# A change to a kernel

A Trainium2 kernel in raw Bass. Each change is traced through the code before it is run; then its result is given, and at the end why.

## The inputs

From the reference program:

~~~python
kernel_name = 'mk_gnn_ffn_d1_gnn_r32_d41fe6'
~~~

The reference program's inputs, by name, type and shape:

~~~text
x: float32 [96, 1024]
src: int32 [1536]
dst: int32 [1536]
edge_type_5: int32 [1536]
L0_gnn_edge_type_weights: float32 [4]
L0_gnn_wq: float32 [1024, 1024]
L0_gnn_bq: float32 [1024]
L0_gnn_wk: float32 [1024, 1024]
L0_gnn_bk: float32 [1024]
L0_gnn_wv: float32 [1024, 1024]
L0_gnn_bv: float32 [1024]
L0_gnn_wiq: float32 [1024, 1024]
L0_gnn_biq: float32 [1024]
L0_gnn_wik: float32 [1024, 1024]
L0_gnn_bik: float32 [1024]
L0_gnn_wiv: float32 [1024, 1024]
L0_gnn_biv: float32 [1024]
L0_gnn_wo: float32 [1024, 1024]
L0_gnn_bo: float32 [1024]
L0_ffn_W1: float32 [8, 1024, 128]
L0_ffn_b1: float32 [8, 128]
L0_ffn_W2: float32 [8, 128, 1024]
L0_ffn_b2: float32 [8, 1024]
L0_ffn_Wr: float32 [1024, 8]
L0_ffn_br: float32 [8]
~~~

## The kernel

This version passes the check below.

~~~python
from contextlib import ExitStack
import concourse.bass as bass
from concourse import mybir
ALU = mybir.AluOpType
ACT = mybir.ActivationFunctionType
F32 = mybir.dt.float32
F32R = mybir.dt.float32r
BF16 = mybir.dt.bfloat16
I32 = mybir.dt.int32
AX_X = mybir.AxisListType.X
P = 128
N = 96
D = 1024
KT = D // P
HEADS = 16
HD = D // HEADS
EDGES = 1536
EC = EDGES // P
EXPERTS = 8
TYPES = 4
EPS = 1e-5
SCALE = 1.0 / HD ** 0.5
ABSENT = -1.0e30
WQ, WK, WIQ, WIK, WV, WIV, WO, W1, W2 = range(9)
MATS = 9
STATIONARY = (WQ, WIQ, WIK)
HALF_FIRST = (WK, WV, WIV, W1)
PER = 2
HALF = D // 2
KG = KT // 2
CPM = 4
CHUNKS = MATS * CPM
ORDER = [(m, i) for m in (WQ, WK) for i in range(CPM)]
ORDER += [(WIQ, 0), (WV, 0), (WIQ, 1), (WIK, 0), (WV, 1), (WIK, 1), (WIQ, 2), (WV, 2), (WIQ, 3), (WIK, 2), (WV, 3), (WIK, 3)]
ORDER += [(m, i) for m in (WIV, WO, W1, W2) for i in range(CPM)]
WHOLE = [c for c in range(CHUNKS) if ORDER[c][0] in STATIONARY]
SPLIT = [c for c in range(CHUNKS) if ORDER[c][0] not in STATIONARY]
DIGIT = 16
RING = 8
PARTS = 5
WARM = 8
WARM_2 = 4
WARM_LN = 10
ACC = 3
def gnn_ffn_kernel(nc, xT, x, weights, cols, edge_cols, edge_rows, type_weights, bo, b1, br, b2, out):
    ctx = ExitStack()
    with ctx:
        def sb(name, shape, dt=F32):
            return ctx.enter_context(nc.sbuf_tensor(name, shape, dt))
        def bank(name):
            return ctx.enter_context(nc.psum_tensor(name, [P, 512], F32))
        def sem(name):
            return ctx.enter_context(nc.semaphore(name))
        ring = sb("ring", [P, RING, KG, HALF])
        w_hi = sb("w_hi", [P, PARTS, KG, HALF], F32R)
        w_lo = sb("w_lo", [P, PARTS, KG, HALF], F32R)
        xc = sb("xc", [P, KT, N])
        q = sb("q", [P, KT, N])
        k = sb("k", [P, KT, N])
        q2 = sb("q2", [P, KT, N])
        k2 = sb("k2", [P, KT, N])
        x_sb, sq = q2, k2
        v = xc
        ao = k
        xnT = q
        a_hi = sb("a_hi", [P, KT, N], F32R)
        a_lo = sb("a_lo", [P, KT, N], F32R)
        g_hi = sb("g_hi", [P, KT, N], F32R)
        g_lo = sb("g_lo", [P, KT, N], F32R)
        v2n = sb("v2n", [N, HEADS, HD])
        nat = v2n[:, :, :].rearrange("p h d -> p (h d)")
        prob = sb("prob", [P, 4, 4, N])
        probT = sb("probT", [P, 4, 4, N])
        x1_all = sb("x1_all", [P, D])
        x1 = x1_all[0:N, :]
        hid_all = sb("hid_all", [P, D])
        hid = hid_all[0:N, :]
        res = v2n[:, :, :].rearrange("p h d -> p (h d)")
        x1_sq = [t[0:N, :, :].rearrange("p t n -> p (t n)")[:, 0:HALF] for t in (q2, k2)]
        b1_all = sb("b1_all", [P, D])
        b1_sb = b1_all[0:N, :]
        x1_sum = sb("x1_sum", [N, 2])
        x1_mean = sb("x1_mean", [N, 1])
        x1_var = sb("x1_var", [N, 2])
        part = sb("part", [P, 2, N])
        rstd = sb("rstd", [P, N])
        rscr_n = sb("rscr_n", [N, 2])
        rstd_n = sb("rstd_n", [N, 2])
        rdiag = sb("rdiag", [N, N])
        cols_sb = sb("cols_sb", [P, 6 + EXPERTS, 8])
        bias = cols_sb[:, 0:6, :]
        wr = cols_sb[:, 6:14, :]
        b2_sb = prob[0:EXPERTS, :, :, :].rearrange("p g h n -> p (g h n)")[:, 0:D]
        br_sb = sb("br_sb", [N, EXPERTS])
        ident = sb("ident", [P, P])
        mean_w = sb("mean_w", [P, P])
        ones = sb("ones", [N, P])
        mhalf = sb("mhalf", [N, 1])
        ecol = sb("ecol", [P, 3, EC], I32)
        ecol_f = sb("ecol_f", [P, 3, EC])
        erow = probT[0:2, :, :, :].rearrange("p g h n -> p (g h n)").bitcast(I32)
        erow_b = v2n[0:2, :, :].rearrange("p h d -> p (h d)").bitcast(BF16)[:, 0:EDGES]
        key_w = sb("key_w", [2, P], BF16)
        key_w_i = sb("key_w_i", [2, P], I32)
        keys = prob[:, :, :, :].rearrange("p g h n -> p (g h n)")
        key_col = sb("key_col", [P, EC])
        weight_of_col = sb("weight_of_col", [P, EC])
        later = x1_all[:, 0:P]
        same = k2[:, :, :].rearrange("p t n -> p (t n)").bitcast(BF16)
        dup = sb("dup", [P, 2, EC])
        code = sb("code", [P, EC])
        iota_i = x1_all[:, P:P + N].bitcast(I32)
        iota_f = x1_all[:, P + N:P + 2 * N]
        src_hot = k2[:, :, :].rearrange("p t n -> p (t n)").bitcast(BF16)[:, 0:EC * N].rearrange("p (c n) -> p c n", c=EC)
        dst_hot = hid_all[:, :].bitcast(BF16)[:, 0:EC * N].rearrange("p (c n) -> p c n", c=EC)
        cell = sb("cell", [N, N])
        digit_i = sb("digit_i", [N, N], I32)
        cell_t = sb("cell_t", [N, N])
        mask = sb("mask", [N, N])
        tw = sb("tw", [N, 4, TYPES])
        smax = sb("smax", [N, 4, 4])
        ssum = sb("ssum", [N, 4, 4])
        sinv = sb("sinv", [N, 4, 4])
        logit = sb("logit", [N, EXPERTS])
        top = sb("top", [N, 8])
        ntop = sb("ntop", [N, 1])
        gate = sb("gate", [N, EXPERTS])
        gsum = sb("gsum", [N, 2])
        gateT = sb("gateT", [EXPERTS, N])
        warm = b1_all[:, 0:256].bitcast(BF16)
        acc = [bank(f"acc{i}") for i in range(ACC)]
        aux = [bank(f"aux{i}") for i in range(4)]
        stat = bank("stat")
        w_landed = [sem(f"w_landed{i}") for i in range(RING)]
        x_landed = sem("x_landed")
        xn_landed = sem("xn_landed")
        cols_landed = sem("cols_landed")
        edges_landed = sem("edges_landed")
        rows_landed = sem("rows_landed")
        small_landed = sem("small_landed")
        b2_landed = sem("b2_landed")
        const_done = sem("const_done")
        warm_ready = sem("warm_ready")
        chunk_done = sem("chunk_done")
        evac = sem("evac")
        hi_done = sem("hi_done")
        lo_done = sem("lo_done")
        part_ready = sem("part_ready")
        mean_done = sem("mean_done")
        centered = sem("centered")
        squared = sem("squared")
        sq_ready = sem("sq_ready")
        var_done = sem("var_done")
        var_out = sem("var_out")
        rstd_n_ready = sem("rstd_n_ready")
        rdiag_ready = sem("rdiag_ready")
        rstd_done = sem("rstd_done")
        xb_ready = sem("xb_ready")
        step = sem("step")
        pool_step = sem("pool_step")
        act_step = sem("act_step")
        rows_ready = sem("rows_ready")
        keys_done = sem("keys_done")
        keys_out = sem("keys_out")
        codes_ready = sem("codes_ready")
        src_ready = sem("src_ready")
        dst_ready = sem("dst_ready")
        cells_done = sem("cells_done")
        tw_ready = sem("tw_ready")
        scores_done = sem("scores_done")
        scores_out = sem("scores_out")
        prob_ready = sem("prob_ready")
        exped = sem("exped")
        prob_normed = sem("prob_normed")
        probT_done = sem("probT_done")
        probT_out = sem("probT_out")
        xc_hi = sem("xc_hi")
        xc_lo = sem("xc_lo")
        k_nat = sem("k_nat")
        kT_done = sem("kT_done")
        k_ready = sem("k_ready")
        v_nat = sem("v_nat")
        vT_done = sem("vT_done")
        v_ready = sem("v_ready")
        v_hi = sem("v_hi")
        v_lo = sem("v_lo")
        v2n_out = sem("v2n_out")
        heads_done = sem("heads_done")
        ao_ready = sem("ao_ready")
        ao_hi = sem("ao_hi")
        ao_lo = sem("ao_lo")
        x1_ready = sem("x1_ready")
        x1_centered = sem("x1_centered")
        x1_squared = sem("x1_squared")
        xnT_done = sem("xnT_done")
        xn_hi = sem("xn_hi")
        xnT_out = sem("xnT_out")
        xn_lo = sem("xn_lo")
        logits_done = sem("logits_done")
        logits_ready = sem("logits_ready")
        gate_exped = sem("gate_exped")
        gate_ready = sem("gate_ready")
        gateT_done = sem("gateT_done")
        gateT_out = sem("gateT_out")
        hid_ready = sem("hid_ready")
        gelu_done = sem("gelu_done")
        weighed = sem("weighed")
        hidT_done = sem("hidT_done")
        hid_hi = sem("hid_hi")
        hid_lo = sem("hid_lo")
        res_ready = sem("res_ready")
        stored = sem("stored")
        block = ctx.enter_context(nc.Block())
        def half(t, p):
            return t[:, PER * p:PER * (p + 1), :]
        def quad(t, i):
            return t[:, KG * i:KG * (i + 1), :]
        def cut(t, i):
            return t[:, HALF * i:HALF * (i + 1)]
        def quad_psum(b):
            return b[:, 0:KG * N].rearrange("p (t n) -> p t n", t=KG)
        nat_bank = {(WK, 0): acc[1], (WK, 1): acc[2], (WV, 0): stat, (WV, 1): stat, (WIV, 0): acc[0],
                    (WIV, 1): acc[1], (WO, 0): acc[2], (WO, 1): stat, (W1, 0): acc[0], (W1, 1): acc[1],
                    (W2, 0): acc[2], (W2, 1): stat}
        W2_QUARTERS = ((stat, 0, HALF // 2), (acc[0], HALF // 2, HALF))
        def chunk_of(c):
            m, i = ORDER[c]
            return (m, i % 2, i // 2) if m in HALF_FIRST else (m, i // 2, i % 2)
        def parts_of(c):
            return SPLIT.index(c) % PARTS
        def acc_of(c):
            return acc[WHOLE.index(c) % ACC]
        def landed(engine, c):
            engine.wait_ge(w_landed[c % RING], 16 * (c // RING + 1))
        @block.sync
        def _(sp):
            sp.dma_start(x_sb[:, :, :], xT).then_inc(x_landed, 16)
            for c in range(CHUNKS):
                if c >= RING:
                    old = c - RING
                    if old in SPLIT:
                        sp.wait_ge(lo_done, SPLIT.index(old) + 1)
                    else:
                        sp.wait_ge(chunk_done, old + 1)
                sp.dma_start(ring[:, c % RING], weights[c]).then_inc(w_landed[c % RING], 16)
            for i in range(3):
                sp.wait_ge(res_ready, i + 1)
                lo, hi = (0, HALF, 3 * HALF // 2, D)[i:i + 2]
                sp.dma_start(out[:, lo:hi], res[:, lo:hi]).then_inc(stored, 16)
            sp.wait_ge(stored, 16 * 3)
        @block.gpsimd
        def _(pool):
            pool.memset(warm[:, :], 0.0).then_inc(warm_ready, 1)
            pool.memset(mean_w[:, :], 1.0 / D).then_inc(const_done, 1)
            pool.memset(ones[:, :], 1.0).then_inc(const_done, 1)
            pool.memset(mhalf[:, :], -0.5).then_inc(const_done, 1)
            for c in range(EC):
                last = pool.memset(weight_of_col[:, c:c + 1], 2.0 * DIGIT ** c)
            last.then_inc(const_done, 1)
            pool.memset(ident[:, :], 0.0).then_inc(pool_step, 1)
            pool.memset(later[:, :], 1.0).then_inc(pool_step, 1)
            pool.wait_ge(pool_step, 2)
            pool.affine_select(out=ident[:, :], in_=ident[:, :], compare_op=ALU.not_equal, fill=1.0, base=0,
                               pattern=[[-1, P]], channel_multiplier=1).then_inc(const_done, 1)
            pool.affine_select(out=later[:, :], in_=later[:, :], compare_op=ALU.is_gt, fill=0.0, base=0,
                               pattern=[[1, P]], channel_multiplier=-1).then_inc(const_done, 1)
            pool.iota(iota_i[:, :], pattern=[[1, N]], base=0, channel_multiplier=0).then_inc(pool_step, 1)
            pool.iota(key_w_i[:, :], pattern=[[0, P]], base=N, channel_multiplier=1 - N).then_inc(pool_step, 1)
            pool.wait_ge(pool_step, 4)
            pool.tensor_copy(key_w[:, :], key_w_i[:, :]).then_inc(const_done, 1)
            pool.tensor_copy(iota_f[:, :], iota_i[:, :]).then_inc(const_done, 1)
            pool.wait_ge(const_done, 8)
            pool.wait_ge(var_out, 1)
            pool.tensor_tensor(rstd_n[:, 0:1], rscr_n[:, 0:1], mhalf[:, :], ALU.pow).then_inc(rstd_n_ready, 1)
            pool.wait_ge(codes_ready, 1)
            for c in range(EC):
                last = pool.tensor_scalar(dst_hot[:, c], iota_f[:, :], ecol_f[:, 1, c:c + 1], code[:, c:c + 1],
                                          ALU.is_equal, ALU.mult)
            last.then_inc(dst_ready, 1)
            pool.wait_ge(xn_landed, 32)
            pool.tensor_tensor(x1[:, :], x1[:, :], hid[:, :], ALU.add).then_inc(xb_ready, 1)
            pool.wait_ge(var_out, 2)
            pool.tensor_tensor(rstd_n[:, 1:2], rscr_n[:, 1:2], mhalf[:, :], ALU.pow).then_inc(rstd_n_ready, 1)
        @block.scalar
        def _(act):
            act.dma_start(cols_sb[:, :, :], cols).then_inc(cols_landed, 16)
            act.dma_start(ecol[:, :, :], edge_cols).then_inc(edges_landed, 16)
            act.dma_start(erow[:, :], edge_rows).then_inc(rows_landed, 16)
            act.dma_start(tw[:, 0, :], type_weights.to_broadcast([N, TYPES])).then_inc(small_landed, 16)
            act.dma_start(br_sb[:, :], br.to_broadcast([N, EXPERTS])).then_inc(small_landed, 16)
            act.wait_ge(centered, 2)
            act.activation(sq[:, :, :], xc[:, :, :], ACT.Square).then_inc(squared, 1)
            act.copy(g_hi[:, :, :], xc[:, :, :]).then_inc(xc_hi, 1)
            for i in range(3):
                act.wait_ge(keys_done, i + 1)
                act.copy(keys[:, 512 * i:512 * (i + 1)], aux[i][:, :]).then_inc(keys_out, 1)
            def split_hi(c):
                landed(act, c)
                if SPLIT.index(c) >= PARTS:
                    act.wait_ge(chunk_done, SPLIT[SPLIT.index(c) - PARTS] + 1)
                act.copy(w_hi[:, parts_of(c)], ring[:, c % RING]).then_inc(hi_done, 1)
            def natural_out(m, h, done):
                act.wait_ge(chunk_done, ORDER.index((m, 2 * h + 1)) + 1)
                act.activation(cut(nat, h), nat_bank[m, h][0:N, :], ACT.Copy, scale=rstd_n[:, 0:1]).then_inc(done, 1)
            for c in range(4, 8):
                split_hi(c)
            act.wait_ge(rstd_n_ready, 1)
            natural_out(WK, 0, k_nat)
            act.wait_ge(small_landed, 32)
            act.activation(tw[:, 1, :], tw[:, 0, :], ACT.Abs).then_inc(act_step, 1)
            act.wait_ge(act_step, 1)
            act.activation(tw[:, 2, :], tw[:, 1, :], ACT.Exp, scale=-1.0).then_inc(act_step, 1)
            act.wait_ge(act_step, 2)
            act.activation(tw[:, 3, :], tw[:, 2, :], ACT.Ln, bias=1.0).then_inc(tw_ready, 1)
            split_hi(9)
            natural_out(WK, 1, k_nat)
            def softmax_exp(g):
                act.wait_ge(prob_ready, g + 1)
                for i in range(4):
                    last = act.activation(prob[0:N, g, i], prob[0:N, g, i], ACT.Exp, bias=smax[:, g, i:i + 1],
                                          accum_out=ssum[:, g, i:i + 1])
                last.then_inc(exped, 1)
            def gelu(i):
                act.wait_ge(hid_ready, i + 1)
                act.activation(cut(hid, i), cut(hid, i), ACT.Gelu).then_inc(gelu_done, 1)
                act.wait_ge(gelu_done, i + 1)
                act.wait_ge(gate_ready, 1)
                for e in range(4 * i, 4 * i + 4):
                    units = hid[:, P * e:P * (e + 1)]
                    last = act.activation(units, units, ACT.Copy, scale=gate[:, e:e + 1])
                last.then_inc(weighed, 1)
            def hidden_hi(i):
                act.wait_ge(hidT_done, i + 1)
                act.copy(quad(g_hi, i), quad_psum(aux[i])).then_inc(hid_hi, 1)
            def probT_copy(g):
                act.wait_ge(probT_done, g + 1)
                act.copy(probT[0:N, g], aux[g][0:N, 0:4 * N].rearrange("p (h n) -> p h n", h=4)).then_inc(probT_out, 1)
            def v2n_copy(i):
                act.wait_ge(chunk_done, 22 + 2 * i)
                act.copy(v2n[:, 8 * i:8 * i + 8], nat_bank[WIV, i][0:N, :].rearrange("p (h d) -> p h d", h=8))\
                    .then_inc(v2n_out, 1)
            def attention_hi(i):
                act.wait_ge(ao_ready, i + 1)
                act.copy(quad(a_hi, i), quad(ao, i)).then_inc(ao_hi, 1)
            def value_hi(i):
                act.wait_ge(v_ready, i + 1)
                act.copy(quad(a_hi, i), quad(v, i)).then_inc(v_hi, 1)
            split_hi(12)
            split_hi(15)
            act.wait_ge(kT_done, 2)
            natural_out(WV, 0, v_nat)
            value_hi(0)
            softmax_exp(0)
            softmax_exp(1)
            split_hi(18)
            split_hi(20)
            split_hi(21)
            natural_out(WV, 1, v_nat)
            split_hi(22)
            value_hi(1)
            split_hi(23)
            act.wait_ge(cells_done, 1)
            act.dma_start(x1[:, :], x).then_inc(xn_landed, 16)
            act.dma_start(hid[:, :], bo.to_broadcast([N, D])).then_inc(xn_landed, 16)
            act.dma_start(b1_sb[:, :], b1.to_broadcast([N, D])).then_inc(small_landed, 16)
            probT_copy(0)
            probT_copy(1)
            softmax_exp(2)
            v2n_copy(0)
            softmax_exp(3)
            split_hi(24)
            attention_hi(0)
            split_hi(25)
            probT_copy(2)
            probT_copy(3)
            v2n_copy(1)
            split_hi(26)
            act.dma_start(b2_sb, b2).then_inc(b2_landed, 16)
            split_hi(27)
            attention_hi(1)
            for c in range(28, 31):
                split_hi(c)
            for i in range(2):
                act.wait_ge(xnT_done, i + 1)
                act.copy(quad(a_hi, i), quad_psum(aux[i])).then_inc(xn_hi, 1)
            for i in range(2):
                act.wait_ge(xn_lo, i + 1)
                act.copy(quad(xnT, i), quad_psum(aux[i])).then_inc(xnT_out, 1)
            for i in range(2):
                act.activation(x1_sq[i], cut(hid, i), ACT.Square, scale=1.0 / D ** 0.5, accum_out=x1_var[:, i:i + 1])\
                    .then_inc(x1_squared, 1)
            split_hi(31)
            split_hi(32)
            act.wait_ge(logits_ready, 1)
            act.activation(gate[:, :], logit[:, :], ACT.Exp, bias=ntop[:, :]).then_inc(gate_exped, 1)
            act.activation(ntop[:, :], ntop[:, :], ACT.Gelu)
            split_hi(33)
            gelu(0)
            hidden_hi(0)
            split_hi(34)
            gelu(1)
            split_hi(35)
            hidden_hi(1)
        @block.vector
        def _(dve):
            steps = [0]
            def then(ins):
                steps[0] += 1
                ins.then_inc(step, 1)
                dve.wait_ge(step, steps[0])
            def pair(c):
                return acc_of(c)[:, 0:PER * N].rearrange("p (t n) -> p t n", t=PER)
            def biases(m, p):
                return bias[:, m, PER * p:PER * (p + 1)].unsqueeze(2).to_broadcast([P, PER, N])
            rstd_pair = rstd[:, :].unsqueeze(1).to_broadcast([P, PER, N])
            dve.wait_ge(x_landed, 16)
            dve.tensor_reduce(part[:, 0], x_sb[:, :, :].rearrange("p t n -> p n t"), axis=AX_X, op=ALU.add)\
                .then_inc(part_ready, 1)
            dve.wait_ge(mean_done, 1)
            for i in range(2):
                dve.tensor_tensor(quad(xc, i), quad(x_sb, i), stat[:, 0:N].unsqueeze(1).to_broadcast([P, KG, N]),
                                  ALU.subtract).then_inc(centered, 1)
            dve.wait_ge(squared, 1)
            dve.tensor_reduce(part[:, 1], sq[:, :, :].rearrange("p t n -> p n t"), axis=AX_X, op=ALU.add)\
                .then_inc(sq_ready, 1)
            dve.wait_ge(rows_landed, 16)
            dve.tensor_copy(erow_b, erow).then_inc(rows_ready, 1)
            dve.wait_ge(edges_landed, 16)
            then(dve.tensor_copy(ecol_f[:, :, :], ecol[:, :, :]))
            then(dve.tensor_scalar(code[:, :], ecol_f[:, 2, :], 0.0, float(TYPES), ALU.is_equal, ALU.mult))
            then(dve.tensor_tensor(code[:, :], code[:, :], ecol_f[:, 2, :], ALU.add))
            dve.wait_ge(const_done, 8)
            dve.tensor_tensor(code[:, :], code[:, :], weight_of_col[:, :], ALU.mult).then_inc(codes_ready, 1)
            then(dve.scalar_tensor_tensor(key_col[:, :], ecol_f[:, 0, :], float(N), ecol_f[:, 1, :],
                                          ALU.mult, ALU.add))
            dve.wait_ge(var_done, 1)
            dve.tensor_scalar(rscr_n[:, 0:1], stat[0:N, 128:129], EPS, None, ALU.add).then_inc(var_out, 1)
            dve.wait_ge(rstd_n_ready, 1)
            dve.tensor_scalar(rdiag[:, :], ident[0:N, 0:N], rstd_n[:, 0:1], None, ALU.mult).then_inc(rdiag_ready, 1)
            dve.wait_ge(rstd_done, 1)
            then(dve.tensor_copy(rstd[:, :], stat[:, 256:256 + N]))
            dve.wait_ge(cols_landed, 16)
            def evacuate(c):
                m, p = ORDER[c]
                dve.wait_ge(chunk_done, c + 1)
                if m == WQ:
                    then(dve.tensor_tensor(half(q, p), pair(c), rstd_pair, ALU.mult))
                    dve.tensor_tensor(half(q, p), half(q, p), biases(0, p), ALU.add).then_inc(evac, 1)
                else:
                    to = {WIQ: q2, WIK: k2}[m]
                    b = {WIQ: 2, WIK: 3}[m]
                    dve.tensor_tensor(half(to, p), pair(c), biases(b, p), ALU.add).then_inc(evac, 1)
            def count_later():
                dve.wait_ge(keys_out, 3)
                for c in range(EC):
                    last = dve.scalar_tensor_tensor(same[:, P * c:P * (c + 1)], keys[:, P * c:P * (c + 1)],
                                                    key_col[:, c:c + 1], later[:, :], ALU.is_equal, ALU.mult,
                                                    accum_out=dup[:, 0, c:c + 1])
                then(last)
            def one_hot_sources():
                then(dve.scalar_tensor_tensor(dup[:, 1], dup[:, 0], float(P), ecol_f[:, 0, :], ALU.mult, ALU.add))
                dve.tensor_tensor(src_hot[:, :, :], iota_f[:, :].unsqueeze(1).to_broadcast([P, EC, N]),
                                  dup[:, 1, :].unsqueeze(2).to_broadcast([P, EC, N]), ALU.is_equal)\
                    .then_inc(src_ready, 1)
            def build_mask():
                dve.wait_ge(tw_ready, 1)
                then(dve.scalar_tensor_tensor(tw[:, 1, :], tw[:, 0, :], 0.0, tw[:, 3, :], ALU.max, ALU.add))
                dve.wait_ge(cells_done, 1)
                then(dve.scalar_tensor_tensor(cell[:, :], ident[0:N, 0:N], 2.0 * TYPES / DIGIT, aux[3][0:N, 0:N],
                                              ALU.mult, ALU.add))
                then(dve.tensor_scalar(mask[:, :], cell[:, :], 0.0, ABSENT, ALU.is_equal, ALU.mult))
                then(dve.tensor_scalar(digit_i[:, :], cell[:, :].bitcast(I32), 22, 7,
                                       ALU.logical_shift_right, ALU.bitwise_and))
                then(dve.tensor_copy(cell[:, :], digit_i[:, :]))
                for t in range(TYPES):
                    then(dve.tensor_scalar(cell_t[:, :], cell[:, :], float((0, 2, 3, 4)[t]), tw[:, 1, t:t + 1],
                                           ALU.is_equal, ALU.mult))
                    then(dve.tensor_tensor(mask[:, :], mask[:, :], cell_t[:, :], ALU.add))
            def scores(g):
                dve.wait_ge(scores_done, g // 2 + 1)
                s = prob[0:N, g]
                dve.scalar_tensor_tensor(s, aux[g][0:N, 0:4 * N].rearrange("p (h n) -> p h n", h=4), SCALE,
                                         mask[:, :].unsqueeze(1).to_broadcast([N, 4, N]), ALU.mult, ALU.add)\
                    .then_inc(scores_out, 1)
                dve.wait_ge(scores_out, g + 1)
                then(dve.tensor_reduce(smax[:, g], s, axis=AX_X, op=ALU.max))
                dve.tensor_scalar(smax[:, g], smax[:, g], -1.0, None, ALU.mult).then_inc(prob_ready, 1)
            def normalise(g):
                dve.wait_ge(exped, g + 1)
                s = prob[0:N, g]
                then(dve.reciprocal(sinv[:, g], ssum[:, g]))
                dve.tensor_tensor(s, s, sinv[:, g].unsqueeze(2).to_broadcast([N, 4, N]), ALU.mult)\
                    .then_inc(prob_normed, 1)
            def split_lo(c):
                dve.wait_ge(hi_done, SPLIT.index(c) + 1)
                dve.tensor_tensor(w_lo[:, parts_of(c)], ring[:, c % RING], w_hi[:, parts_of(c)].bitcast(F32),
                                  ALU.subtract).then_inc(lo_done, 1)
            def key_tiles(i):
                dve.wait_ge(kT_done, i + 1)
                dve.tensor_tensor(quad(k, i), quad_psum(aux[i]),
                                  bias[:, 1, KG * i:KG * (i + 1)].unsqueeze(2).to_broadcast([P, KG, N]), ALU.add)\
                    .then_inc(k_ready, 1)
            def value_tiles(i):
                dve.wait_ge(vT_done, i + 1)
                dve.tensor_tensor(quad(v, i), quad_psum((aux[0], stat)[i]),
                                  bias[:, 4, KG * i:KG * (i + 1)].unsqueeze(2).to_broadcast([P, KG, N]), ALU.add)\
                    .then_inc(v_ready, 1)
            def value_lo(i):
                dve.wait_ge(v_ready, i + 1)
                dve.wait_ge(v_hi, i + 1)
                dve.tensor_tensor(quad(a_lo, i), quad(v, i), quad(a_hi, i).bitcast(F32), ALU.subtract).then_inc(v_lo, 1)
            evacuate(0)
            dve.wait_ge(xc_hi, 1)
            dve.tensor_tensor(g_lo[:, :, :], xc[:, :, :], g_hi[:, :, :].bitcast(F32), ALU.subtract).then_inc(xc_lo, 1)
            evacuate(1)
            evacuate(2)
            split_lo(4)
            evacuate(3)
            split_lo(5)
            split_lo(6)
            split_lo(7)
            count_later()
            split_lo(9)
            one_hot_sources()
            key_tiles(0)
            key_tiles(1)
            evacuate(8)
            split_lo(12)
            evacuate(10)
            build_mask()
            evacuate(11)
            split_lo(15)
            evacuate(13)
            value_tiles(0)
            value_lo(0)
            evacuate(14)
            def attention_sum(i):
                dve.wait_ge(heads_done, i + 1)
                dve.tensor_tensor(quad(ao, i), quad_psum(aux[i]),
                                  bias[:, 5, KG * i:KG * (i + 1)].unsqueeze(2).to_broadcast([P, KG, N]), ALU.add)\
                    .then_inc(ao_ready, 1)
            def attention_lo(i):
                dve.wait_ge(ao_ready, i + 1)
                dve.wait_ge(ao_hi, i + 1)
                dve.tensor_tensor(quad(a_lo, i), quad(ao, i), quad(a_hi, i).bitcast(F32), ALU.subtract)\
                    .then_inc(ao_lo, 1)
            def first_residual(i):
                dve.wait_ge(chunk_done, 27 + i)
                dve.scalar_tensor_tensor(cut(x1, i), nat_bank[WO, i][0:N, :], 1.0, cut(x1, i), ALU.mult, ALU.add,
                                         accum_out=x1_sum[:, i:i + 1]).then_inc(x1_ready, 1)
            scores(0)
            scores(1)
            normalise(0)
            normalise(1)
            split_lo(18)
            evacuate(16)
            split_lo(20)
            evacuate(17)
            split_lo(21)
            split_lo(22)
            evacuate(19)
            value_tiles(1)
            value_lo(1)
            scores(2)
            scores(3)
            normalise(2)
            split_lo(23)
            normalise(3)
            attention_sum(0)
            split_lo(24)
            attention_lo(0)
            split_lo(25)
            split_lo(26)
            attention_sum(1)
            attention_lo(1)
            split_lo(27)
            split_lo(28)
            dve.wait_ge(xb_ready, 1)
            first_residual(0)
            first_residual(1)
            dve.wait_ge(x1_ready, 2)
            then(dve.tensor_scalar(x1_mean[:, :], x1_sum[:, 0:1], x1_sum[:, 1:2], 1.0 / D, ALU.add, ALU.mult))
            for i in range(2):
                dve.tensor_scalar(cut(hid, i), cut(x1, i), x1_mean[:, :], None, ALU.subtract).then_inc(x1_centered, 1)
            for i in range(2):
                dve.wait_ge(xn_hi, i + 1)
                dve.tensor_tensor(quad(a_lo, i), quad_psum(aux[i]), quad(a_hi, i).bitcast(F32), ALU.subtract)\
                    .then_inc(xn_lo, 1)
            split_lo(29)
            dve.wait_ge(x1_squared, 2)
            dve.tensor_scalar(rscr_n[:, 1:2], x1_var[:, 0:1], x1_var[:, 1:2], EPS, ALU.add, ALU.add).then_inc(var_out, 1)
            split_lo(30)
            dve.wait_ge(logits_done, 1)
            dve.wait_ge(small_landed, 48)
            dve.wait_ge(rstd_n_ready, 2)
            then(dve.scalar_tensor_tensor(logit[:, :], aux[2][0:N, 0:EXPERTS], rstd_n[:, 1:2], br_sb[:, :],
                                          ALU.mult, ALU.add))
            then(dve.max(top[:, :], logit[:, :]))
            dve.tensor_scalar(ntop[:, :], top[:, 0:1], -1.0, None, ALU.mult).then_inc(logits_ready, 1)
            dve.wait_ge(gate_exped, 1)
            then(dve.scalar_tensor_tensor(gate[:, :], logit[:, :], top[:, 1:2], gate[:, :], ALU.is_ge, ALU.mult))
            then(dve.tensor_reduce(gsum[:, 0:1], gate[:, :], axis=AX_X, op=ALU.add))
            then(dve.reciprocal(gsum[:, 1:2], gsum[:, 0:1]))
            dve.tensor_scalar(gate[:, :], gate[:, :], gsum[:, 1:2], None, ALU.mult).then_inc(gate_ready, 1)
            def hidden(i):
                dve.wait_ge(chunk_done, 30 + 2 * i)
                dve.scalar_tensor_tensor(cut(hid, i), nat_bank[W1, i][0:N, :], rstd_n[:, 1:2], cut(b1_sb, i),
                                         ALU.mult, ALU.add).then_inc(hid_ready, 1)
            def hidden_lo(i):
                dve.wait_ge(hid_hi, i + 1)
                dve.tensor_tensor(quad(g_lo, i), quad_psum(aux[i]), quad(g_hi, i).bitcast(F32), ALU.subtract)\
                    .then_inc(hid_lo, 1)
            hidden(0)
            split_lo(31)
            dve.wait_ge(gateT_done, 1)
            dve.tensor_copy(gateT[:, :], aux[3][0:EXPERTS, 0:N]).then_inc(gateT_out, 1)
            split_lo(32)
            hidden_lo(0)
            hidden(1)
            split_lo(33)
            split_lo(34)
            hidden_lo(1)
            split_lo(35)
            for i in range(3):
                dve.wait_ge(chunk_done, 36 + i)
                lo, hi = (0, HALF, 3 * HALF // 2, D)[i:i + 2]
                to = (nat_bank[W2, 0], stat, acc[0])[i]
                dve.tensor_tensor(res[:, lo:hi], to[0:N, lo % HALF:lo % HALF + hi - lo], x1[:, lo:hi], ALU.add)\
                    .then_inc(res_ready, 1)
        @block.tensor
        def _(pe):
            def stationary_chunk(c, rhs, ready):
                landed(pe, c)
                if WHOLE.index(c) >= ACC:
                    pe.wait_ge(evac, WHOLE.index(c) - ACC + 1)
                w = ring[:, c % RING].rearrange("p a b -> p (a b)").rearrange("p (t k j) -> p t k j", t=PER, k=KT)
                for t in range(PER):
                    for kt in range(KT):
                        if t == 0:
                            ready(kt)
                        last = nc.tensor.matmul(acc_of(c)[:, N * t:N * (t + 1)], w[:, t, kt],
                                                rhs[:, kt], start=(kt == 0), stop=(kt == KT - 1))
                last.then_inc(chunk_done, 1)
            def nothing(kt):
                pass
            def split_chunk(c, hi, lo, bank=None, first=0, end=HALF):
                m, kg, h = chunk_of(c)
                pe.wait_ge(lo_done, SPLIT.index(c) + 1)
                out_ = (bank or nat_bank[m, h])[0:N, first:end]
                for i in range(KG):
                    kt = KG * kg + i
                    nc.tensor.matmul(out_, hi[:, kt], w_hi[:, parts_of(c), i, first:end], start=(m != W2 and kg == 0 and i == 0),
                                     stop=False)
                    nc.tensor.matmul(out_, hi[:, kt], w_lo[:, parts_of(c), i, first:end], start=False, stop=False)
                    last = nc.tensor.matmul(out_, lo[:, kt], w_hi[:, parts_of(c), i, first:end], start=False,
                                            stop=(kg == 1 and i == KG - 1))
                last.then_inc(chunk_done, 1)
            def keep_warm(n):
                idle = mean_w[:, :].bitcast(BF16)
                for i in range(n):
                    nc.tensor.matmul(aux[3][:, 0:2 * P], idle[:, 0:P], idle[:, :], start=True, stop=True)
            pe.wait_ge(warm_ready, 1)
            for i in range(WARM):
                nc.tensor.matmul(acc[ACC - 1][:, :], warm[:, 0:P], warm[:, :], start=True, stop=True)
            pe.wait_ge(const_done, 8)
            pe.wait_ge(part_ready, 1)
            nc.tensor.matmul(stat[:, 0:N], mean_w[:, :], part[:, 0], start=True, stop=True).then_inc(mean_done, 1)
            for i in range(WARM_2):
                nc.tensor.matmul(acc[ACC - 1][:, :], warm[:, 0:P], warm[:, :], start=True, stop=True)
            def ready_centered(kt):
                if kt % 4 == 0:
                    pe.wait_ge(centered, kt // 4 + 1)
            stationary_chunk(0, xc, ready_centered)
            pe.wait_ge(sq_ready, 1)
            nc.tensor.matmul(stat[0:N, 128:129], part[:, 1], mean_w[:, 0:1], start=True, stop=True).then_inc(var_done, 1)
            stationary_chunk(1, xc, nothing)
            pe.wait_ge(rdiag_ready, 1)
            nc.tensor.matmul(stat[:, 256:256 + N], ones[:, :], rdiag[:, :], start=True, stop=True).then_inc(rstd_done, 1)
            pe.wait_ge(rows_ready, 1)
            for i in range(3):
                nc.tensor.matmul(aux[i][:, :], key_w[:, :], erow_b[:, 512 * i:512 * (i + 1)],
                                 start=True, stop=True).then_inc(keys_done, 1)
            def natural_transposed(to, rows, i):
                for t in range(KG):
                    kt = KG * i + t
                    last = nc.tensor.transpose(to[:, N * t:N * (t + 1)], rows[:, P * kt:P * (kt + 1)], ident[0:N, 0:N])
                return last
            stationary_chunk(2, xc, nothing)
            stationary_chunk(3, xc, nothing)
            pe.wait_ge(xc_lo, 1)
            pe.wait_ge(evac, 2)
            split_chunk(4, g_hi, g_lo)
            split_chunk(5, g_hi, g_lo)
            pe.wait_ge(evac, 3)
            split_chunk(6, g_hi, g_lo)
            pe.wait_ge(k_nat, 1)
            pe.wait_ge(keys_out, 3)
            natural_transposed(aux[0], nat, 0).then_inc(kT_done, 1)
            split_chunk(7, g_hi, g_lo)
            def ready_q(kt):
                if kt == 0:
                    pe.wait_ge(evac, 4)
            def ready_k(kt):
                if kt % KG == 0:
                    pe.wait_ge(k_ready, kt // KG + 1)
            stationary_chunk(8, q, ready_q)
            pe.wait_ge(k_nat, 2)
            natural_transposed(aux[1], nat, 1).then_inc(kT_done, 1)
            split_chunk(9, g_hi, g_lo)
            stationary_chunk(10, q, nothing)
            pe.wait_ge(src_ready, 1)
            pe.wait_ge(dst_ready, 1)
            for c in range(EC):
                last = nc.tensor.matmul(aux[3][0:N, 0:N], src_hot[:, c], dst_hot[:, c],
                                        start=(c == 0), stop=(c == EC - 1))
            last.then_inc(cells_done, 1)
            stationary_chunk(11, k, ready_k)
            split_chunk(12, g_hi, g_lo)
            stationary_chunk(13, k, nothing)
            pe.wait_ge(v_nat, 1)
            natural_transposed(aux[0], nat, 0).then_inc(vT_done, 1)
            stationary_chunk(14, q, nothing)
            def all_scores(half):
                for h in range(8 * half, 8 * half + 8):
                    g, i, s = 2 * (h // 8) + h % 2, (h % 8) // 2, HD * (h % 2)
                    last = nc.tensor.matmul(aux[g][0:N, N * i:N * (i + 1)], q2[s:s + HD, h // 2], k2[s:s + HD, h // 2],
                                            start=True, stop=True)
                last.then_inc(scores_done, 1)
            pe.wait_ge(evac, WHOLE.index(13) + 1)
            pe.wait_ge(v_ready, 1)
            all_scores(0)
            split_chunk(15, g_hi, g_lo)
            stationary_chunk(16, q, nothing)
            stationary_chunk(17, k, nothing)
            split_chunk(18, g_hi, g_lo)
            stationary_chunk(19, k, nothing)
            pe.wait_ge(v_nat, 2)
            natural_transposed(stat, nat, 1).then_inc(vT_done, 1)
            pe.wait_ge(v_lo, 1)
            split_chunk(20, a_hi, a_lo)
            pe.wait_ge(evac, len(WHOLE))
            all_scores(1)
            def probs_transposed(g):
                pe.wait_ge(prob_normed, g + 1)
                for i in range(4):
                    last = nc.tensor.transpose(aux[g][0:N, N * i:N * (i + 1)], prob[0:N, g, i], ident[0:N, 0:N])
                last.then_inc(probT_done, 1)
            def attend(i):
                pe.wait_ge(v2n_out, i + 1)
                pe.wait_ge(probT_out, 2 * i + 2)
                for t in range(4):
                    for s in range(2):
                        h = 2 * (4 * i + t) + s
                        g, j = 2 * (h // 8) + h % 2, (h % 8) // 2
                        last = nc.tensor.matmul(aux[i][HD * s:HD * (s + 1), N * t:N * (t + 1)], v2n[:, h],
                                                probT[0:N, g, j], start=True, stop=True)
                last.then_inc(heads_done, 1)
            probs_transposed(0)
            probs_transposed(1)
            pe.wait_ge(v_lo, 2)
            split_chunk(21, a_hi, a_lo)
            split_chunk(22, a_hi, a_lo)
            attend(0)
            split_chunk(23, a_hi, a_lo)
            probs_transposed(2)
            probs_transposed(3)
            pe.wait_ge(ao_lo, 1)
            split_chunk(24, a_hi, a_lo)
            attend(1)
            split_chunk(25, a_hi, a_lo)
            pe.wait_ge(ao_lo, 2)
            split_chunk(26, a_hi, a_lo)
            split_chunk(27, a_hi, a_lo)
            keep_warm(WARM_LN)
            pe.wait_ge(x1_centered, 1)
            natural_transposed(aux[0], hid, 0).then_inc(xnT_done, 1)
            pe.wait_ge(x1_centered, 2)
            natural_transposed(aux[1], hid, 1).then_inc(xnT_done, 1)
            keep_warm(WARM_LN)
            pe.wait_ge(xn_lo, 1)
            split_chunk(28, a_hi, a_lo)
            pe.wait_ge(xn_lo, 2)
            pe.wait_ge(xnT_out, 2)
            for kt in range(KT):
                last = nc.tensor.matmul(aux[2][0:N, 0:EXPERTS], xnT[:, kt], wr[:, kt], start=(kt == 0), stop=(kt == KT - 1))
            last.then_inc(logits_done, 1)
            split_chunk(29, a_hi, a_lo)
            split_chunk(30, a_hi, a_lo)
            pe.wait_ge(gate_ready, 1)
            nc.tensor.transpose(aux[3][0:EXPERTS, 0:N], gate[:, :], ident[0:N, 0:N]).then_inc(gateT_done, 1)
            split_chunk(31, a_hi, a_lo)
            pe.wait_ge(weighed, 1)
            natural_transposed(aux[0], hid, 0).then_inc(hidT_done, 1)
            pe.wait_ge(gateT_out, 1)
            pe.wait_ge(b2_landed, 16)
            nc.tensor.matmul(nat_bank[W2, 0][0:N, :], gateT[:, :], cut(b2_sb, 0), start=True, stop=False)
            for to, first, end in W2_QUARTERS:
                nc.tensor.matmul(to[0:N, first:end], gateT[:, :], b2_sb[:, HALF + first:HALF + end], start=True, stop=False)
            pe.wait_ge(hid_lo, 1)
            split_chunk(32, g_hi, g_lo)
            pe.wait_ge(weighed, 2)
            natural_transposed(aux[1], hid, 1).then_inc(hidT_done, 1)
            for quarter in W2_QUARTERS:
                split_chunk(33, g_hi, g_lo, *quarter)
            pe.wait_ge(hid_lo, 2)
            split_chunk(34, g_hi, g_lo)
            for quarter in W2_QUARTERS:
                split_chunk(35, g_hi, g_lo, *quarter)
def kernel(x, src, dst, edge_type_5, L0_gnn_edge_type_weights, L0_gnn_wq, L0_gnn_bq, L0_gnn_wk, L0_gnn_bk, L0_gnn_wv,
           L0_gnn_bv, L0_gnn_wiq, L0_gnn_biq, L0_gnn_wik, L0_gnn_bik, L0_gnn_wiv, L0_gnn_biv, L0_gnn_wo, L0_gnn_bo,
           L0_ffn_W1, L0_ffn_b1, L0_ffn_W2, L0_ffn_b2, L0_ffn_Wr, L0_ffn_br):
    import numpy as np
    import concourse.bacc as bacc
    from concourse.bass_utils import run_bass_kernel_spmd
    a = np.asarray
    def stationary(w_out_in):
        return a(w_out_in).reshape(CPM, PER, P, KT, P).transpose(0, 4, 1, 3, 2).reshape(CPM, P, KG, HALF)
    def moving(w_in_out, half_first=False):
        order = (3, 0, 2, 1, 4) if half_first else (0, 3, 2, 1, 4)
        return w_in_out.reshape(2, KG, P, 2, HALF).transpose(order).reshape(CPM, P, KG, HALF)
    mats = [stationary(L0_gnn_wq), moving(a(L0_gnn_wk).T, half_first=True), stationary(L0_gnn_wiq),
            stationary(L0_gnn_wik), moving(a(L0_gnn_wv).T, half_first=True),
            moving(a(L0_gnn_wiv).T, half_first=True), moving(a(L0_gnn_wo).T), moving(a(L0_ffn_W1).transpose(1, 0, 2), half_first=True), moving(a(L0_ffn_W2))]
    biases = np.stack([a(b).reshape(8, P) for b in (L0_gnn_bq, L0_gnn_bk, L0_gnn_biq, L0_gnn_bik, L0_gnn_bv,
                                                    L0_gnn_biv)])
    router = a(L0_ffn_Wr).reshape(KT, P, EXPERTS)
    edges = np.stack([a(e) for e in (src, dst, edge_type_5)])
    arrays = {
        "xT": np.ascontiguousarray(a(x).T.reshape(KT, P, N).transpose(1, 0, 2)),
        "x": a(x),
        "weights": np.stack([mats[m][i] for m, i in ORDER]),
        "cols": np.ascontiguousarray(np.concatenate([biases.transpose(2, 0, 1), router.transpose(1, 0, 2)], axis=1)),
        "edge_cols": np.ascontiguousarray(edges.reshape(3, EC, P).transpose(2, 0, 1)),
        "edge_rows": np.ascontiguousarray(edges[0:2]),
        "type_weights": a(L0_gnn_edge_type_weights).reshape(1, TYPES),
        "bo": a(L0_gnn_bo).reshape(1, D),
        "b1": a(L0_ffn_b1).reshape(1, D),
        "br": a(L0_ffn_br).reshape(1, EXPERTS),
        "b2": a(L0_ffn_b2),
    }
    nc = bacc.Bacc("TRN2", target_bir_lowering=False, num_devices=1)
    args = [nc.dram_tensor(n, v.shape, mybir.dt.from_np(v.dtype), kind="ExternalInput").ap() for n, v in arrays.items()]
    args.append(nc.dram_tensor("out", (N, D), F32, kind="ExternalOutput").ap())
    gnn_ffn_kernel(nc, *args)
    r = run_bass_kernel_spmd(nc, [arrays], core_ids=[0])
    return r.results[0]["out"]
~~~

## The check

Each version is built for the chip and then run in the instruction-level simulator with its race detector on. The run must end, and the outputs must be finite and agree with the reference within bounds. A version can fail by a data race, a semaphore race, a deadlock, NaN or inf, wrong values, a read of memory that it has not written, or a refusal by the build. The simulator fills memory that was never written with NaN and refuses most reads of bytes that still belong to an earlier tile.

## Change 1, to the kernel above

~~~diff
--- before.py
+++ after.py
@@ -41,6 +41,7 @@
 WARM = 8
 WARM_2 = 4
 WARM_LN = 10
+WARM_XN = 4
 ACC = 3
 def gnn_ffn_kernel(nc, xT, x, weights, cols, edge_cols, edge_rows, type_weights, bo, b1, br, b2, out):
     ctx = ExitStack()
@@ -211,10 +212,12 @@
         res_ready = sem("res_ready")
         stored = sem("stored")
         block = ctx.enter_context(nc.Block())
-        def half(t, p):
+        def pair_of(t, p):
             return t[:, PER * p:PER * (p + 1), :]
         def quad(t, i):
             return t[:, KG * i:KG * (i + 1), :]
+        def pair_psum(b):
+            return b[:, 0:PER * N].rearrange("p (t n) -> p t n", t=PER)
         def cut(t, i):
             return t[:, HALF * i:HALF * (i + 1)]
         def quad_psum(b):
@@ -380,12 +383,12 @@
             attention_hi(1)
             for c in range(28, 31):
                 split_hi(c)
-            for i in range(2):
+            for i in range(4):
                 act.wait_ge(xnT_done, i + 1)
-                act.copy(quad(a_hi, i), quad_psum(aux[i])).then_inc(xn_hi, 1)
-            for i in range(2):
+                act.copy(pair_of(a_hi, i), pair_psum(aux[i])).then_inc(xn_hi, 1)
+            for i in range(4):
                 act.wait_ge(xn_lo, i + 1)
-                act.copy(quad(xnT, i), quad_psum(aux[i])).then_inc(xnT_out, 1)
+                act.copy(pair_of(xnT, i), pair_psum(aux[i])).then_inc(xnT_out, 1)
             for i in range(2):
                 act.activation(x1_sq[i], cut(hid, i), ACT.Square, scale=1.0 / D ** 0.5, accum_out=x1_var[:, i:i + 1])\
                     .then_inc(x1_squared, 1)
@@ -395,6 +398,8 @@
             act.activation(gate[:, :], logit[:, :], ACT.Exp, bias=ntop[:, :]).then_inc(gate_exped, 1)
             act.activation(ntop[:, :], ntop[:, :], ACT.Gelu)
             split_hi(33)
+            act.wait_ge(gateT_done, 1)
+            act.copy(gateT[:, :], aux[3][0:EXPERTS, 0:N]).then_inc(gateT_out, 1)
             gelu(0)
             hidden_hi(0)
             split_hi(34)
@@ -444,12 +449,12 @@
                 m, p = ORDER[c]
                 dve.wait_ge(chunk_done, c + 1)
                 if m == WQ:
-                    then(dve.tensor_tensor(half(q, p), pair(c), rstd_pair, ALU.mult))
-                    dve.tensor_tensor(half(q, p), half(q, p), biases(0, p), ALU.add).then_inc(evac, 1)
+                    then(dve.tensor_tensor(pair_of(q, p), pair(c), rstd_pair, ALU.mult))
+                    dve.tensor_tensor(pair_of(q, p), pair_of(q, p), biases(0, p), ALU.add).then_inc(evac, 1)
                 else:
                     to = {WIQ: q2, WIK: k2}[m]
                     b = {WIQ: 2, WIK: 3}[m]
-                    dve.tensor_tensor(half(to, p), pair(c), biases(b, p), ALU.add).then_inc(evac, 1)
+                    dve.tensor_tensor(pair_of(to, p), pair(c), biases(b, p), ALU.add).then_inc(evac, 1)
             def count_later():
                 dve.wait_ge(keys_out, 3)
                 for c in range(EC):
@@ -580,11 +585,12 @@
             first_residual(1)
             dve.wait_ge(x1_ready, 2)
             then(dve.tensor_scalar(x1_mean[:, :], x1_sum[:, 0:1], x1_sum[:, 1:2], 1.0 / D, ALU.add, ALU.mult))
-            for i in range(2):
-                dve.tensor_scalar(cut(hid, i), cut(x1, i), x1_mean[:, :], None, ALU.subtract).then_inc(x1_centered, 1)
-            for i in range(2):
+            for i in range(4):
+                dve.tensor_scalar(hid[:, PER * P * i:PER * P * (i + 1)], x1[:, PER * P * i:PER * P * (i + 1)],
+                                  x1_mean[:, :], None, ALU.subtract).then_inc(x1_centered, 1)
+            for i in range(4):
                 dve.wait_ge(xn_hi, i + 1)
-                dve.tensor_tensor(quad(a_lo, i), quad_psum(aux[i]), quad(a_hi, i).bitcast(F32), ALU.subtract)\
+                dve.tensor_tensor(pair_of(a_lo, i), pair_psum(aux[i]), pair_of(a_hi, i).bitcast(F32), ALU.subtract)\
                     .then_inc(xn_lo, 1)
             split_lo(29)
             dve.wait_ge(x1_squared, 2)
@@ -612,8 +618,6 @@
                     .then_inc(hid_lo, 1)
             hidden(0)
             split_lo(31)
-            dve.wait_ge(gateT_done, 1)
-            dve.tensor_copy(gateT[:, :], aux[3][0:EXPERTS, 0:N]).then_inc(gateT_out, 1)
             split_lo(32)
             hidden_lo(0)
             hidden(1)
@@ -643,12 +647,14 @@
                 last.then_inc(chunk_done, 1)
             def nothing(kt):
                 pass
-            def split_chunk(c, hi, lo, bank=None, first=0, end=HALF):
+            def split_chunk(c, hi, lo, bank=None, first=0, end=HALF, made=None):
                 m, kg, h = chunk_of(c)
                 pe.wait_ge(lo_done, SPLIT.index(c) + 1)
                 out_ = (bank or nat_bank[m, h])[0:N, first:end]
                 for i in range(KG):
                     kt = KG * kg + i
+                    if made is not None and kt % PER == 0:
+                        pe.wait_ge(made, kt // PER + 1)
                     nc.tensor.matmul(out_, hi[:, kt], w_hi[:, parts_of(c), i, first:end], start=(m != W2 and kg == 0 and i == 0),
                                      stop=False)
                     nc.tensor.matmul(out_, hi[:, kt], w_lo[:, parts_of(c), i, first:end], start=False, stop=False)
@@ -658,7 +664,7 @@
             def keep_warm(n):
                 idle = mean_w[:, :].bitcast(BF16)
                 for i in range(n):
-                    nc.tensor.matmul(aux[3][:, 0:2 * P], idle[:, 0:P], idle[:, :], start=True, stop=True)
+                    nc.tensor.matmul(acc[1][:, 0:2 * P], idle[:, 0:P], idle[:, :], start=True, stop=True)
             pe.wait_ge(warm_ready, 1)
             for i in range(WARM):
                 nc.tensor.matmul(acc[ACC - 1][:, :], warm[:, 0:P], warm[:, :], start=True, stop=True)
@@ -680,9 +686,9 @@
             for i in range(3):
                 nc.tensor.matmul(aux[i][:, :], key_w[:, :], erow_b[:, 512 * i:512 * (i + 1)],
                                  start=True, stop=True).then_inc(keys_done, 1)
-            def natural_transposed(to, rows, i):
-                for t in range(KG):
-                    kt = KG * i + t
+            def natural_transposed(to, rows, i, tiles=KG):
+                for t in range(tiles):
+                    kt = tiles * i + t
                     last = nc.tensor.transpose(to[:, N * t:N * (t + 1)], rows[:, P * kt:P * (kt + 1)], ident[0:N, 0:N])
                 return last
             stationary_chunk(2, xc, nothing)
@@ -772,15 +778,13 @@
             split_chunk(26, a_hi, a_lo)
             split_chunk(27, a_hi, a_lo)
             keep_warm(WARM_LN)
-            pe.wait_ge(x1_centered, 1)
-            natural_transposed(aux[0], hid, 0).then_inc(xnT_done, 1)
-            pe.wait_ge(x1_centered, 2)
-            natural_transposed(aux[1], hid, 1).then_inc(xnT_done, 1)
-            keep_warm(WARM_LN)
-            pe.wait_ge(xn_lo, 1)
-            split_chunk(28, a_hi, a_lo)
-            pe.wait_ge(xn_lo, 2)
-            pe.wait_ge(xnT_out, 2)
+            for i in range(4):
+                pe.wait_ge(x1_centered, i + 1)
+                natural_transposed(aux[i], hid, i, PER).then_inc(xnT_done, 1)
+            keep_warm(WARM_XN)
+            split_chunk(28, a_hi, a_lo, made=xn_lo)
+            pe.wait_ge(xn_lo, 4)
+            pe.wait_ge(xnT_out, 4)
             for kt in range(KT):
                 last = nc.tensor.matmul(aux[2][0:N, 0:EXPERTS], xnT[:, kt], wr[:, kt], start=(kt == 0), stop=(kt == KT - 1))
             last.then_inc(logits_done, 1)
@@ -788,14 +792,15 @@
             split_chunk(30, a_hi, a_lo)
             pe.wait_ge(gate_ready, 1)
             nc.tensor.transpose(aux[3][0:EXPERTS, 0:N], gate[:, :], ident[0:N, 0:N]).then_inc(gateT_done, 1)
+            pe.wait_ge(hid_ready, 1)
+            pe.wait_ge(gateT_out, 1)
+            pe.wait_ge(b2_landed, 16)
+            for to, first, end in W2_QUARTERS:
+                nc.tensor.matmul(to[0:N, first:end], gateT[:, :], b2_sb[:, HALF + first:HALF + end], start=True, stop=False)
             split_chunk(31, a_hi, a_lo)
             pe.wait_ge(weighed, 1)
             natural_transposed(aux[0], hid, 0).then_inc(hidT_done, 1)
-            pe.wait_ge(gateT_out, 1)
-            pe.wait_ge(b2_landed, 16)
             nc.tensor.matmul(nat_bank[W2, 0][0:N, :], gateT[:, :], cut(b2_sb, 0), start=True, stop=False)
-            for to, first, end in W2_QUARTERS:
-                nc.tensor.matmul(to[0:N, first:end], gateT[:, :], b2_sb[:, HALF + first:HALF + end], start=True, stop=False)
             pe.wait_ge(hid_lo, 1)
             split_chunk(32, g_hi, g_lo)
             pe.wait_ge(weighed, 2)
~~~

### Trace

1. The diff, hunk by hunk.
- New constant `WARM_XN = 4`.
- `half` is renamed `pair_of`, and `pair_psum(b)` is added: columns 0:192 as [P, 2, 96].
- ACT: `xn_hi` and `xnT_out` loops go from two quads to four pairs, over aux[0..3].
- ACT: the `gateT` copy from aux[3] arrives after `split_hi(33)`.
- DVE: `evacuate` uses the new name. Centering and `xn_lo` become four trips. The `gateT` copy leaves.
- PE: `split_chunk` gains `made`, `keep_warm` writes acc[1] instead of aux[3], and `natural_transposed` gains `tiles`.
- PE: the LN transposes go to aux[0..3], then `keep_warm(4)`, chunk 28 with `made=xn_lo`, and waits for 4.
- PE: the `W2_QUARTERS` bias matmuls move before chunk 31, behind `hid_ready` 1, `gateT_out` 1 and `b2_landed` 16.

2. Names. Is any `half(...)` call left? Its callers were the three lines in `evacuate`, all rewritten; `all_scores(half)` only has a parameter of that name. The local `pair(c)` in the vector block is separate from `pair_of` and `pair_psum`. Nothing dangles.

3. Indices of the four-way split. Trip 0 centers hid columns 0:256, trip 2 columns 512:768, trip 3 columns 768:1024. `natural_transposed(aux[i], hid, i, PER)` takes kt = 2i + t, so trip 0 reads tiles 0 and 1, trip 3 tiles 6 and 7 (columns 768:1024), writing bank columns 0:192. `pair_psum` reads 0:192 and `pair_of(a_hi, 3)` is tiles 6:8. All eight tiles are covered, each from bytes its own trip wrote. Other `natural_transposed` calls keep tiles = 4.

4. Are aux[2] and aux[3] free when the transposes write them? Their last readers are `probT_copy(2)` and `probT_copy(3)` on ACT. `attend(1)` has `pe.wait_ge(probT_out, 2 * i + 2)`, that is 4, before chunk 25. aux[0] and aux[1] were last read by `attention_sum(0)` and `(1)`; `ao_lo` 2, waited before chunk 26, follows both on DVE through `ao_ready`. All four banks are free.

5. `keep_warm` into acc[1]. Who read acc[1] last? `nat_bank[WIV, 1]` is acc[1], chunks 22 and 23, read by `v2n_copy(1)`. `attend(1)` waits `v2n_out` 2 before chunk 25, and the warmups follow chunk 27. Earlier stationary results in acc[1] were evacuated by `pe.wait_ge(evac, len(WHOLE))`. The next user is chunk 30 (W1, kg 0, h 1), whose first matmul has `start=True`, so the scribbled values are overwritten and the bits cleared. Both warmup runs precede chunk 30 on the in-order PE, so no live sum is hit.

6. Bank sharing between ACT and DVE on aux[i]. ACT reads aux[i] after `xnT_done` i+1; DVE reads after `xn_hi` i+1; ACT reads again after `xn_lo` i+1. For i = 0, 2 and 3 the three reads form a chain, each on the completion of the previous one. PE writes a different bank for each i, so a transpose into aux[3] beside an ACT read of aux[0] does not collide; the Trainium skill's PSUM page limits the hazard to the same bank and quadrant.

7. Chunk 28 with `made`. `chunk_of(28)` gives kg 0, h 0, so kt = 0..3: at kt 0 it waits `xn_lo` 1, at kt 2 it waits 2. Pair 0 is tiles 0,1 and pair 1 tiles 2,3, and `xn_lo` i+1 also implies the matching `a_hi`. Chunk 29 uses kt 4..7; `pe.wait_ge(xn_lo, 4)` stands before it. The router matmul reads `xnT` tiles 0..7 after `xnT_out` 4. It writes aux[2], whose pair 2 reads by both ACT and DVE have finished by then. Overwriting a_hi by ACT waits on `xnT_done`, issued after chunk 27; the TensorE page states matmuls complete in program order, so chunk 27's reads are over.

8. `x1_sq` reads both halves of hid. Is every centering trip finished? ACT has passed `xnT_done` 4, and PE incremented that only after `x1_centered` 4. The later overwrite of hid by `hidden(0)` sits behind DVE's `x1_squared` 2 wait and its earlier `xn_hi` 4 wait, so the transposes are finished too.

9. The moved `gateT` copy. aux[3] is written by the gate transpose after PE's `xnT_out` 4 and `xn_lo` 4, so pair 3 is no longer being read. ACT reads aux[3] after `gateT_done` 1 and writes `gateT`; PE reads `gateT` after `gateT_out` 1. Nothing writes aux[3] afterwards. ScalarE reading PSUM is legal.

10. Could the new ACT wait make a cycle? ACT reaches it after `logits_ready`, `gate_exped` and `split_hi(33)`. That split needs SPLIT index 21 - 5 = 16, chunk 28 done (`chunk_done` 29). Chunk 28 does not depend on later ACT work. PE's gate transpose needs chunks 29 and 30, whose `split_lo` precede the logits on DVE, and `gate_ready`, which needs only `gate_exped`. PE then waits `hid_ready` 1: `hidden(0)` comes right after `gate_ready` on DVE and needs `chunk_done` 30, chunk 29. Next is `gateT_out`, ready from ACT. Chunk 31 needs `split_lo(31)`, right behind `hidden(0)`, fed by `split_hi(31)` which ACT passed earlier. `weighed` 1 follows from `gelu(0)`. DVE's `hidden_lo(0)` waits `hid_hi` 1, after `hidT_done` 1, after chunk 31; no edge returns to `hidden(1)`. No cycle appears.

11. The early quarter biases. They write stat 0:256 and acc[0] 256:512 with `start=True`. acc[0] holds W1 half 0 until `hidden(0)` reads it on DVE; the added `pe.wait_ge(hid_ready, 1)` waits for exactly that instruction. stat's last reader is `first_residual(1)`, before centering on DVE, and PE has seen `x1_centered` 4. Chunk 31 accumulates in acc[1], the first-half bias goes to acc[2], and hidden transposes use aux[0], aux[1]; none clears bits in stat or acc[0]. Chunks 33 and 35 then add with `start=False` because `m != W2` is false. Values are kept.

12. Weighing: no buffer grows, every moved access has a wait, and sums keep their terms. The riskiest new access is the bias matmul into acc[0] before chunk 31, closed by `pe.wait_ge(hid_ready, 1)`; next is `keep_warm` on acc[1], closed by `v2n_out` 2. The forecast is a pass.

Verdict before the run: it passes the check (chance of passing: 93 in 100).

### Result

The version passed the check.

## Why change 1 passed

A near version failed with a data race:

~~~text
PsumBankConflict: PSUM bank conflict (core 0): PE WRITE(acc0) and the earlier DVE READ(acc0) both use PSUM bank 0, partitions 0-31, and nothing orders them: the earlier instruction is DVE instruction #126 and engine PE is only synchronized with DVE instructions through #125.
[cut]
~~~

From that version to this one:

~~~diff
--- before.py
+++ after.py
@@ -793,4 +793,5 @@
             pe.wait_ge(gate_ready, 1)
             nc.tensor.transpose(aux[3][0:EXPERTS, 0:N], gate[:, :], ident[0:N, 0:N]).then_inc(gateT_done, 1)
+            pe.wait_ge(hid_ready, 1)
             pe.wait_ge(gateT_out, 1)
             pe.wait_ge(b2_landed, 16)
~~~

The riskiest access is the pair of bias matmuls over `W2_QUARTERS`, now issued before chunk 31. One of them writes `acc[0]` columns 256 to 512 with `start=True`. `nat_bank` also gives `acc[0]` to `(W1, 0)`, and `hidden(0)` on the vector engine reads that sum from partitions 0 to 95.

The near version differs by one line, `pe.wait_ge(hid_ready, 1)`. Without it the tensor engine's latest tie to the vector engine is `gate_ready`, incremented by the last `gate` instruction, just before `hidden(0)`. The message fits: PE WRITE(acc0) against DVE READ(acc0), with PE synchronized through #125 while the read is #126. It names the bank and the engines but not the source lines; counted from one down the printed vector block, #125 is that `gate` instruction and #126 is `hidden(0)`. `gateT_out` does not help, since the scalar engine now increments it, before its own wait for `hid_ready` in `gelu(0)`. With the line, the write waits for the read itself, because `hidden(0)` increments `hid_ready`.

In the kernel before the change the same matmuls followed `pe.wait_ge(weighed, 1)`, reached only after `hid_ready`, and a `gateT_out` incremented by a vector copy after `hidden(0)`.

The rule comes from the message: two engines on one PSUM bank and quadrant need an order. The Trainium skill's PSUM page agrees, and says the hardware raises an error instead of stalling. Behaviour on the chip was not run.

The trace in hindsight. The forecast was right. Step 11 decided it: it found `acc[0]` shared between the early bias matmuls and `hidden(0)`, and closed it with `pe.wait_ge(hid_ready, 1)`, the line whose absence gave the near version its race. Step 12 ranked that access first.

The recount of step 10 holds: `SPLIT.index(33)` is 21, and entry 16 of `SPLIT` is chunk 28, so the wait is `chunk_done` 29. In step 5, chunk 30 is indeed W1, first half of K, second output half, in `acc[1]`.

The pass settles the doubts about a cycle through the moved `gateT` copy and about `keep_warm` in `acc[1]` for the simulator only. No step rested on left-out lines.

To carry over. When a matmul is moved earlier into a PSUM bank that held another sum, find that sum's last reader on another engine and check that a wait covers that very instruction, not the one before it. When a copy moves to another engine, recheck which orders its semaphore used to carry.
